# A change to a kernel

A Trainium2 kernel in raw Bass. Each change is traced through the code before it is run; then its result is given, and at the end why.

## The inputs

The reference program's inputs, by name, type and shape:

~~~text
x: float32 [3327, 128]
adj: float32 [3327, 3327]
L0_gnn_W: float32 [128, 128]
L0_gnn_b: float32 [128]
L1_gnn_cmt_weight: float32 [4096, 1]
L1_gnn_W: float32 [128, 128]
L1_gnn_a1: float32 [128, 1]
L1_gnn_a2: float32 [128, 1]
L2_gnn_node_weight: float32 [256, 128]
L2_gnn_node_bias: float32 [128]
L2_gnn_edge_weight: float32 [128, 128]
L2_gnn_edge_bias: float32 [128]
L3_gnn_gat_W: float32 [3, 128, 128]
L3_gnn_gat_a: float32 [3, 256, 1]
L3_gnn_edge_Wih: float32 [384, 128]
L3_gnn_edge_Whh: float32 [384, 128]
L3_gnn_edge_bih: float32 [384]
L3_gnn_edge_bhh: float32 [384]
L3_gnn_node_Wih: float32 [384, 128]
L3_gnn_node_Whh: float32 [384, 128]
L3_gnn_node_bih: float32 [384]
L3_gnn_node_bhh: float32 [384]
~~~

## The kernel

This version passes the check below. Parts that the changes do not touch are left out, as marked.

~~~python
from contextlib import ExitStack
import concourse.bass as bass
from concourse import mybir
from concourse.alu_op_type import AluOpType as ALU
ACT = mybir.ActivationFunctionType
AX = mybir.AxisListType
F32, BF16, F16, F8, I8, I32 = (mybir.dt.float32, mybir.dt.bfloat16, mybir.dt.float16, mybir.dt.float8e4,
                               mybir.dt.int8, mybir.dt.int32)
N, F = 3327, 128
P = 128
TILES = -(-N // P)
NP = TILES * P
GROUPS = TILES // 2
GW = 2 * P
CHUNKS = GROUPS
CW = 2 * GW
HEADS = 3
# ... lines 18 to 20 left out
MAX_WIDTH = 512
BLOCKS = [(o, min(MAX_WIDTH, NP - o)) for o in range(0, NP, MAX_WIDTH)]
NB = len(BLOCKS)
BT = MAX_WIDTH // P
G3 = 3 * F
VR = 6 * HEADS
# ... lines 27 to 31 left out
def program(nc, d, out):
    ctx = ExitStack()
    with ctx:
        def sb(name, shape, dt=F32):
            return ctx.enter_context(nc.sbuf_tensor(name, shape, dt))
        def sem(name):
            return ctx.enter_context(nc.semaphore(name))
        x = sb("x", [P, TILES, F])
        y = sb("y", [P, TILES, F])
        xT = sb("xT", [P, NP])
        es = sb("es", [P, TILES, F])
# ... lines 43 to 45 left out
        ring_flat = ring[:].rearrange("p c w -> p (c w)")
        arena = sb("arena", [P, TILES * NP // 4])
        def piece(space, at, width):
            return space[:, at:at + width]
        pos8 = arena[:].bitcast(F8).rearrange("p (t n) -> p t n", t=TILES)
        E = [piece(arena, k * NP, NP) for k in range(3)]
# ... lines 52 to 62 left out
        V = shared[:]
# ... lines 64 to 68 left out
        ub = sb("ub", [P, 2, MAX_WIDTH])
# ... lines 70 to 72 left out
        bench = sb("bench", [P, 4 * GW])
        stage = piece(bench, 0, 2 * GW).rearrange("p (a n) -> p a n", a=2)
# ... lines 75 to 81 left out
        ident = sb("ident", [P, P])
        nid = sb("nid", [P, P])
        ones = sb("ones", [P, P])
# ... lines 85 to 100 left out
        gru = sb("gru", [P, 4, G3])
        gb = sb("gb", [P, 2, 4, F])
# ... lines 103 to 107 left out
        rs, sd, D, dg, mn, fin, back, rz = (cols[:, k, :] for k in range(8))
# ... lines 109 to 123 left out
        MN = sb("MN", [P, TILES, HEADS])
# ... lines 125 to 128 left out
        ps = ctx.enter_context(nc.psum_tensor("ps", [P, 8, MAX_WIDTH], F32))
        ps_flat = ps[:].rearrange("p b n -> p (b n)")
        def UA(par):
            return ps[:, par, 0:GW]
# ... lines 133 to 188 left out
        pre_done = sem("pre_done")
        th_done = sem("th_done")
        gv = sem("gv")
        cand_done = sem("cand_done")
        n_done = sem("n_done")
        gru_done = sem("gru_done")
# ... lines 195 to 216 left out
        g3_done = sem("g3_done")
        g_out = sem("g_out")
# ... lines 219 to 228 left out
        e_exp = sem("e_exp")
        q_ready = sem("q_ready")
        row_used = sem("row_used")
# ... lines 232 to 238 stand in the diff
        fb_bc = sem("fb_bc")
        fb_leaky = sem("fb_leaky")
        fb_ve = sem("fb_ve")
        fb_ac = sem("fb_ac")
# ... lines 243 to 248 stand in the diff
                cells = space[:, 4 * F:16 * F].rearrange("p (k a f) -> p k a f", k=6, a=2)
# ... lines 250 to 256 stand in the diff
        R3 = R2 + NB * TILES
        RELU_TILES = list(range(2, TILES, 3))
        MIN_TILES = [t for t in range(TILES) if t not in RELU_TILES]
        def Z1(k):
            return ps[:, (7, 0, 1, 2, 3, 4, 5)[k % NB], :].rearrange("p (a n) -> p a n", a=2)
        SUMS = 3
# ... lines 263 to 268 stand in the diff
            with eng.Fori(0, (GROUPS - 3) // 2) as i:
                body(i * 2 + 2, 0, i + 1)
                body(i * 2 + 3, 1, i + 1)
# ... lines 272 to 282 left out
        def passed(eng, s):
            eng.sem_inc(s, 1)
        def ge(eng, s, value):
            if not isinstance(value, int) or value > 0:
                eng.wait_ge(s, value)
# ... lines 288 to 296 left out
        def _(sp):
            k = [(x[:], d["x"])]
            k += [(dst, d[name]) for dst, name in ((W0[:], "W0"), (W1[:], "W1"), (W1T, "W1T"), (a1, "a12"), (W2[:], "W2"),
                                                   (gW[:], "gW"), (gWT, "gWT"), (ga, "ga"), (gru[:], "gru"))]
# ... lines 301 to 309 stand in the diff
            def nat_load(t):
                if t == 3:
                    sp.wait_ge(wprod, 1)
# ... lines 313 to 315 left out
            sp.sem_inc(ring_free, CHUNKS)
# ... lines 317 to 385 left out
        def _(pool):
            g_ = nc.gpsimd
            g_.memset(ones[:], 1.0).then_inc(consts, 1)
# ... lines 389 to 393 left out
            g_.memset(gs[:], 0.0).then_inc(consts, 1)
            g_.affine_select(out=lone[:], in_=ones[:, 0:1], compare_op=ALU.is_ge, fill=0.0, base=1 - P,
                             pattern=[[0, 1]], channel_multiplier=1).then_inc(consts, 1)
            for c in range(WINDOWS):
                g_.memset(wcount[:, c:c + 1], float(WINDOWS - c)).then_inc(consts, 1)
                g_.memset(wdown[:, c:c + 1], float(c)).then_inc(consts, 1)
# ... lines 400 to 402 left out
            g_.tensor_scalar(nid[:], ident[:], -1.0, 1.0, ALU.mult, ALU.add).then_inc(consts, 1)
            pool.wait_ge(fade_done, 1)
            for t in range(TILES):
                g_.tensor_scalar(y[:, t], x[:, t], fade[:, t:t + 1], None, ALU.mult).then_inc(xp_done, 1)
            pool.wait_ge(xp_done, TILES)
            g_.tensor_copy(y[:, :, F - 1:F], fade[:, :, None]).then_inc(xp_done, 1)
            for b in range(NB):
                pool.wait_ge(ring_free, CHUNKS + R2 + (b + 1) * TILES)
                for t in tiles_of(b):
                    cut = pos8[:, t, t * P:(t + 1) * P]
                    g_.tensor_tensor(cut, cut, nid[:], ALU.mult, saturate=False).then_inc(cut8, 1)
            def negative_pattern(negative):
                if negative:
                    for n, b, t, o_, w in chunks():
                        if t // BT == b:
                            pool.wait_ge(nblock_in[n % 2], (n // 2 + 1) * 16)
                            cut = unb[:, n % 2, (t % BT) * P:(t % BT + 1) * P]
                            g_.tensor_tensor(cut, cut, nid[:], ALU.mult).then_inc(nblock_cut, 1)
            def ring_cuts(blocks):
                for b in blocks:
                    for t in tiles_of(b):
                        pool.wait_ge(ring_in[t % CHUNKS], ring_count(R3, b, t) * 16)
                        cut = ring[:, t % CHUNKS, (t % BT) * P:(t % BT + 1) * P]
                        g_.tensor_tensor(cut, cut, nid[:], ALU.mult).then_inc(cut_ring, 1)
# ... lines 427 to 429 left out
            def heads(general):
                if general:
                    return
                for n in range(HEADS * TILES):
                    t = n % TILES
                    pool.wait_ge(row_in[n % 3], (n // 3 + 1) * 16)
# ... lines 436 to 441 stand in the diff
            def copy_u(seq, g, par, scale=1.0, src=None):
                act.wait_ge(u_done, seq * GROUPS + g + 1)
                act.wait_ge(z_done, seq * GROUPS + g + (2 if is_(g, 0) else 1))
                return A_(ub[:, par, 0:GW], UA(par) if src is None else src, ACT.Copy, scale=scale)
            def roots(layer):
                act.wait_ge(mv_done, layer + 1)
                A_(std[:, :], var[:, :], ACT.Sqrt, bias=epsc[:], scale=1 / F).then_inc(root, 1)
            def turn_copies(first, banks, sums=None):
                for b, (o_, w) in enumerate(BLOCKS):
                    bank = banks[b % len(banks)]
                    act.wait_ge(turned, first + b + 1)
                    if sums is None:
                        A_(xT[:, o_:o_ + w], ps[:, bank, 0:w], ACT.Copy).then_inc(xT_done, 1)
# ... lines 455 to 460 left out
            for t in range(TILES):
# ... lines 462 to 464 left out
                A_(nat[t % 4], nat[t % 4], ACT.Copy, accum_out=rs[:, t:t + 1]).then_inc(summed, 1)
                act.wait_ge(summed, t + 1)
                A_(sd[:, t:t + 1], rs[:, t:t + 1], ACT.Sqrt, bias=ones[:, 0:1]).then_inc(sd_done, 1)
            groups(act, lambda g, par, n: copy_u(0, g, par, src=U0(g)).then_inc(u_out, 1))
            roots(0)
            turn_copies(0, range(4), xs7)
            act.wait_ge(small, GAP_READY)
            A_(fade, gap, ACT.Exp, scale=-ALPHA).then_inc(fade_done, 1)
            for b, (o_, w) in enumerate(BLOCKS):
                act.wait_ge(f1_done, NB)
                A_(rp[:, o_:o_ + w], ps[:, b, 0:w], ACT.Relu, bias=spans[:, 0:1]).then_inc(rp_done, 1)
            def layer2(general):
                if general:
                    for b, (o_, w) in enumerate(BLOCKS):
                        act.wait_ge(gl_mm, b + 1)
                        A_(shared[:, o_:o_ + w], ps[:, b, 0:w], ACT.Copy).then_inc(gl_bc, 1)
                    for t in range(TILES):
                        act.wait_ge(gl_ve, GL * t + 7)
                        A_(EL[0], EL[0], ACT.Exp, bias=zf[:, 1:2], accum_out=zf[:, 0:1]).then_inc(gl_ac, 1)
                        act.wait_ge(gl_pe, 9 * t + 8)
                        A_(ub[:, 0, 0:P], ps[:, 7, 0:P], ACT.Copy).then_inc(gl_ac, 1)
                    return
                for t in range(TILES):
                    if t in RELU_TILES:
# ... lines 489 to 491 left out
                        A_(EL[t % 4], rp[:], ACT.Relu, scale=-1.0, bias=gap[:, t:t + 1]).then_inc(relu1, 1)
                        act.wait_ge(relu1, RELU_TILES.index(t) + 1)
                        A_(EL[t % 4], EL[t % 4], ACT.Exp, scale=1 - ALPHA, bias=back[:, t:t + 1]).then_inc(exp1, 1)
# ... lines 495 to 515 left out
            for b, (o_, w) in enumerate(BLOCKS):
                par = b % 2
# ... lines 518 to 527 left out
            def gru_tanh(k, w):
                act.wait_ge(pre_done, k + 1)
                A_(w.pre, w.pre, ACT.Tanh, scale=0.5).then_inc(th_done, 1)
            def gru_cand(k, w):
                act.wait_ge(cand_done, k + 1)
                A_(w.n, w.cand, ACT.Tanh).then_inc(n_done, 1)
# ... lines 534 to 546 left out
            def sums_copy(b):
# ... lines 548 to 550 left out
                A_(binned[:, b % 2, 0:w], ps[:, b % 2, 0:w], ACT.Copy).then_inc(sw_out, 1)
            def point_copy(k, b, bank):
                o_, w = BLOCKS[b]
                act.wait_ge(mb_done, k * NB + b + 1)
                A_(tops[k][:, o_:o_ + w], ps[:, bank, 0:w], ACT.Copy).then_inc(mb_out, 1)
# ... lines 556 to 564 left out
            def heads(general):
                if general:
                    edge_cell(GROUPS - 1)
                    act.wait_ge(row_in[0], 16)
                    for k in range(HEADS):
                        for s in range(2):
                            for b, (o_, w) in enumerate(BLOCKS):
                                j = (k * 2 + s) * NB + b
                                act.wait_ge(fb_mm, j + 1)
                                A_(mbc_general[s][:, o_:o_ + w], ps[:, j % 2, 0:w], ACT.Copy).then_inc(fb_bc, 1)
                        with act.Fori(0, GROUPS) as g:
                            for tt in range(2):
# ... lines 577 to 579 left out
                                A_(E[1], E[1], ACT.Exp, bias=zf[:, 1:2], accum_out=zf[:, 0:1]).then_inc(fb_ac, 1)
                                act.wait_ge(fb_pe, i * 9 + 8)
                                passed(act, sync_passed)
                                A_(ub[:, 0, 0:P], ps[:, 7, 0:P], ACT.Copy).then_inc(fb_ac, 1)
                    return
                def weights(k, t):
# ... lines 586 to 588 left out
                    A_(E[n % 3], below[n % 3], ACT.Exp, bias=tt_[:, t * HEADS + k:t * HEADS + k + 1], scale=-WIN).then_inc(e_exp, 1)
                def sums_out(k):
                    for b, (o_, w) in enumerate(BLOCKS):
                        if b == 0:
                            act.wait_ge(row_used, (k + 1) * TILES)
                            ge(act, zh_done, k * NB)
                        A_(UT[:, o_:o_ + w], ps[:, b, 0:w], ACT.Copy).then_inc(ut_out, 1)
                for k in range(HEADS):
                    for t in range(TILES):
# ... lines 598 to 600 left out
                            point_copy(k + 1, POINTS.index(t), 7)
                        weights(k, t)
                        if (k, t) == (0, 1):
# ... lines 604 to 622 stand in the diff
            mm = nc.tensor.matmul
            pe.sem_inc(z_done, 2)
            pe.wait_ge(weights_in, W_ALL)
            mm(ps[:, 7, 0:2], lhsT=W1T, rhs=a1, start=True, stop=True)
            for k in range(HEADS):
                mm(ps[:, 7, 2 + 2 * k:4 + 2 * k], lhsT=gWT[:, k], rhs=ga[:, k], start=True, stop=True)
            pe.wait_ge(consts, CONSTS)
            final = mm(ps[:, 7, P:2 * P], lhsT=lone[:].to_broadcast([P, P]), rhs=W1[:], start=True, stop=True)
            final.then_inc(wprod, 1)
            def product(seq, g, par, w, Z):
                pe.wait_ge(u_out, seq * GROUPS + g + 1)
                pe.wait_ge(z_out, seq * GROUPS + g + (2 if is_(g, 0) else 1))
                for tt in range(2):
                    last = mm(Z(par)[:, tt], lhsT=ub[:, par, tt * P:(tt + 1) * P], rhs=w, start=True, stop=True)
                last.then_inc(z_done, 1)
            def turn(first, before, banks):
                for b, (o_, w) in enumerate(BLOCKS):
# ... lines 640 to 642 left out
                    for q in range(w // P):
                        last = nc.tensor.transpose(ps[:, banks[b % len(banks)], q * P:(q + 1) * P], x[:, o_ // P + q], ident[:])
                    last.then_inc(turned, 1)
# ... lines 646 to 660 left out
            pe.sem_inc(u_done, GROUPS)
            pe.wait_ge(small, MIN_READY)
            mm(ps[0:1, 7, 2 * P:3 * P], lhsT=fin[:, 0:1], rhs=ident[:], start=True, stop=True).then_inc(flag_row, 1)
# ... lines 664 to 671 left out
            for b, (o_, w) in enumerate(BLOCKS):
                mm(ps[:, b, 0:w], lhsT=w12[:, 0:1].to_broadcast([P, P]), rhs=xT[:, o_:o_ + w], start=True,
                   stop=True).then_inc(f1_done, 1)
                if b == 1:
                    pe.wait_ge(small, FM_READY)
# ... lines 677 to 680 left out
            def layer2(general):
                if general:
# ... lines 683 to 705 left out
                    pe.sem_inc(z_done, GROUPS)
# ... lines 707 to 722 left out
            def layer3(negative):
                def product3(b):
# ... lines 725 to 731 left out
                    for tt, t in enumerate(tiles_of(b)):
                        for k, (u, w) in enumerate(parts):
                            last = mm(ps[:, 6 + b % 2, tt * P:(tt + 1) * P], lhsT=u[:, b % 2, tt * P:(tt + 1) * P],
                                      rhs=W2[:, w], start=(k == 0), stop=(k == len(parts) - 1))
                    last.then_inc(z2_done, 1)
                for n, b, t, o_, w in chunks():
                    par = b % 2
# ... lines 739 to 748 left out
                    for k in range(2):
                        mm(ps[:, 2 + par, 0:w], lhsT=x16[:, t, k], rhs=pos8[:, t, o_:o_ + w], start=first and k == 0,
                           stop=final and k == 1)
                    if negative:
                        for k in range(2):
                            mm(ps[:, 4 + par, 0:w], lhsT=x16[:, t, k], rhs=nm16[:, n % 2, 0:w], start=first and k == 0,
                               stop=final and k == 1)
                    mm(ps[:, par, 0:w], lhsT=x[:, t], rhs=ring[:, t % CHUNKS, 0:w], start=first,
                       stop=final).then_inc(ring_free, 1)
                    if t == 4 and b:
# ... lines 759 to 779 stand in the diff
                    if b == 0:
                        pe.wait_ge(x_done, 2 * TILES + t + 1)
                    if t == 0:
                        ge(pe, u3_out, b - 1)
# ... lines 784 to 787 left out
                    mm(ps[:, b % 2, 0:w], lhsT=x[:, t], rhs=ring[:, t % CHUNKS, 0:w], start=(t == 0),
# ... lines 789 to 794 left out
            for t in range(TILES):
                last = mm(ps[:, 3, 6 * t:6 * t + 6], lhsT=xT[:, t * P:(t + 1) * P],
                          rhs=v6[:].rearrange("p a k -> p (a k)"), start=True, stop=True)
            last.then_inc(cols_done, 1)
            dense4(1, {4: lambda: edge_gates(0), 14: lambda: edge_gates(1)})
            def pattern_sums(negative):
                pe.wait_ge(small, GS_READY)
                pe.wait_ge(cut8, TILES)
                for b, (o_, w) in enumerate(BLOCKS):
                    ge(pe, v_out, b - 1)
                    for t in range(TILES):
                        q = 32 * (t % 4)
                        last = mm(ps[q:q + 32, 2 + b % 2, 0:w], lhsT=gs[:, t, 0:32], rhs=pos8[:, t, o_:o_ + w], start=(t < 4),
                                  stop=(t >= TILES - 4) and not negative)
                    if negative:
                        for t in range(TILES):
                            pe.wait_ge(nblock_mask, b * TILES + t + 1)
                            q = 32 * (t % 4)
                            last = mm(ps[q:q + 32, 2 + b % 2, 0:w], lhsT=gs[:, t, VR // 2:], rhs=nm16[:, t % 2, 0:w], start=False,
                                      stop=(t >= TILES - 4))
                            last.then_inc(nblock_used, 1)
                        pe.wait_ge(nblock_used, (b + 1) * TILES)
                        pe.sem_inc(v_done, 1)
                    else:
                        last.then_inc(v_done, 1)
            either(pe, pattern_sums, 0)
            pe.wait_ge(v_out, NB)
            for t in range(TILES):
                last = mm(ps[:, 2, HEADS * t:HEADS * (t + 1)], lhsT=V[:, t * P:(t + 1) * P], rhs=selE[:, 0:HEADS], start=True, stop=True)
            last.then_inc(raw_done, 1)
            def turn_maxima():
                pe.wait_ge(est, MX_READY)
                nc.tensor.transpose(ps[0:HEADS, 3, 0:P], mx3[:], ident[:]).then_inc(tiny, 1)
            def spread_maxima():
                pe.wait_ge(est, M0_READY)
                mm(ps[:, 3, P:P + HEADS], lhsT=ones[0:HEADS, :], rhs=dm[:], start=True, stop=True).then_inc(tiny, 1)
            def turn_range():
                pe.wait_ge(est, RANGE_READY)
                nc.tensor.transpose(ps[0:1, 3, 2 * P:3 * P], rmax[:], ident[:]).then_inc(tiny, 1)
            dense4(2, {2: turn_maxima, 4: spread_maxima, 8: turn_range, 12: lambda: edge_gates(2), 20: lambda: edge_gates(3)})
            def window_sums(b):
# ... lines 836 to 840 left out
                for t in range(TILES):
                    last = mm(ps[:, b % 2, 0:w], lhsT=wh[:, t], rhs=pos8[:, t, o_:o_ + w], start=(t == 0),
                              stop=(t == TILES - 1))
                last.then_inc(sw_done, 1)
            def turn_sums(b):
                pe.wait_ge(sw_out, b + 1)
                ge(pe, win_done, b - 1)
                for tt, t in enumerate(tiles_of(b)):
                    last = nc.tensor.transpose(ps[:, 2 + b % 2, tt * P:(tt + 1) * P], binned[:, b % 2, tt * P:(tt + 1) * P], ident[:])
                last.then_inc(sw_turned, 1)
            def spread_points(k, b, bank, before):
# ... lines 852 to 854 left out
                for tt, t in enumerate(tiles_of(b)):
                    last = mm(ps[:, bank, tt * P:(tt + 1) * P], lhsT=MN[:, t, k:k + 1].to_broadcast([P, P]), rhs=ident[:],
                              start=True, stop=True)
                last.then_inc(mb_done, 1)
# ... lines 859 to 876 left out
            def heads(general):
                if general:
# ... lines 879 to 881 left out
                    for k in range(HEADS):
                        for s in range(2):
                            sel = selE[:, k + s * HEADS:k + s * HEADS + 1].to_broadcast([P, P])
                            for b, (o_, w) in enumerate(BLOCKS):
# ... lines 886 to 889 left out
                                mm(ps[:, j % 2, 0:w], lhsT=sel, rhs=V[:, o_:o_ + w], start=True, stop=True).then_inc(fb_mm, 1)
                        with pe.Fori(0, GROUPS) as g:
                            for tt in range(2):
                                i = k * TILES + g * 2 + tt
                                pe.wait_ge(fb_ve, i * 18 + 11)
                                for b in range(NB):
                                    for q, t in enumerate(tiles_of(b)):
                                        last = nc.tensor.transpose(ps[:, b, q * P:(q + 1) * P], E[1][:, t * P:(t + 1) * P], ident[:])
                                    last.then_inc(fb_pe, 1)
                                pe.wait_ge(fb_ve, i * 18 + 18)
                                for t in range(TILES):
                                    last = mm(ps[:, 7, 0:P], lhsT=x[:, t], rhs=turned_general[:, t * P:(t + 1) * P], start=(t == 0),
                                              stop=(t == TILES - 1))
                                last.then_inc(fb_pe, 1)
                                pe.wait_ge(fb_ac, i * 2 + 2)
                                mm(ps[:, 7, P:2 * P], lhsT=ub[:, 0, 0:P], rhs=gW[:, k], start=True, stop=True).then_inc(fb_pe, 1)
                    return
                def head_product(k, b, bank):
                    pe.wait_ge(ut_out, k * NB + b + 1)
                    if bank == 7:
                        ge(pe, zh_out, k * NB + b)
                        pe.wait_ge(mb_out, min(k + 2, HEADS) * NB)
                    for tt, t in enumerate(tiles_of(b)):
                        last = mm(ps[:, bank, tt * P:(tt + 1) * P], lhsT=UT[:, t * P:(t + 1) * P], rhs=gW[:, k], start=True,
                                  stop=True)
                    last.then_inc(zh_done, 1)
                for k in range(HEADS):
                    for t in range(TILES):
                        n = k * TILES + t
                        pe.wait_ge(q_ready, n + 1)
                        for b, (o_, w) in enumerate(BLOCKS):
                            if t == 0 and k:
                                pe.wait_ge(ut_out, (k - 1) * NB + b + 1)
                            elif t == 0:
# ... lines 924 to 927 left out
                                if b == 4:
                                    pe.wait_ge(g_out, GROUPS)
                            last = mm(ps[:, b, 0:w], lhsT=x[:, t], rhs=E[n % 3][:, o_:o_ + w], start=(t == 0), stop=(t == TILES - 1))
                        last.then_inc(row_used, 1)
                        if k and 1 <= t <= NB:
                            head_product(k - 1, t - 1, 7)
                        if t + 4 in POINTS and k + 1 < HEADS:
                            if k:
                                pe.wait_ge(zh_out, k * NB)
# ... lines 937 to 953 stand in the diff
            node_gates(GROUPS - 1)
        @block.vector
        def _(ve):
            v = nc.vector
            steps = [0]
            def step(ins):
                ins.then_inc(small, 1)
                steps[0] += 1
                ve.wait_ge(small, steps[0])
            ve.sem_inc(z_out, 2)
            step(v.memset(epsc[:], EPS))
# ... lines 965 to 972 stand in the diff
            step(v.tensor_copy(W1x[:, F:F + 1], lone[:]))
            step(v.tensor_reduce(selE[:], selE4[:].rearrange("p a q -> p q a"), AX.X, ALU.add))
            step(v.tensor_copy(v6[:], ps[:, 7, 2:2 + 2 * HEADS].rearrange("p (k a) -> p a k", a=2)))
# ... lines 976 to 981 left out
            def scan(t):
                ve.wait_ge(summed, t + 1)
                v.tensor_reduce(mn[:, t:t + 1], nat[t % 4], AX.X, ALU.min)
                v.tensor_tensor(hb[:, t % 2], nat[t % 4][:, t * P:(t + 1) * P], ident[:], ALU.mult).then_inc(nat_used, 1)
# ... lines 986 to 992 left out
                v.tensor_reduce(dg[:, t:t + 1], hb[:, t % 2], AX.X, ALU.add).then_inc(diag_done, 1)
            def pattern(t):
                for b, (o_, w) in enumerate(BLOCKS):
                    n = t * NB + b
# ... lines 997 to 1007 stand in the diff
            ve.wait_ge(flag_row, 1)
            step(v.tensor_reduce(row[0:1, 0:1], ps[0:1, 7, 2 * P:3 * P], AX.X, ALU.min))
            v.tensor_scalar(flag[0:1, 0:1], row[0:1, 0:1], 0.0, None, ALU.is_lt).then_inc(flag_ready, 1)
# ... lines 1011 to 1128 left out
            def split_x(c):
                cut = slice(2 * c, 2 * c + 2)
                v.tensor_copy(x16[:, cut, 0], x[:, cut]).then_inc(x16_done, 1)
                ve.wait_ge(x16_done, 2 * c + 1)
                v.tensor_tensor(x16[:, cut, 1], x[:, cut], x16[:, cut, 0], ALU.subtract).then_inc(x16_done, 1)
# ... lines 1134 to 1176 left out
            step(v.tensor_copy(part[0], g6))
            step(v.tensor_tensor(gscr, g6, part[0], ALU.subtract))
            step(v.tensor_copy(part[1], gscr))
            step(v.tensor_tensor(gscr, gscr, part[1], ALU.subtract))
# ... lines 1181 to 1196 stand in the diff
                v.scalar_tensor_tensor(w.rh, w.pre[:, :, 0:F], 1.0, w.hn, ALU.add, ALU.mult).then_inc(gv, 1)
                ve.wait_ge(gv, k * 4 + 1)
                v.scalar_tensor_tensor(w.cand, w.rh, 0.5, w.inn, ALU.mult, ALU.add).then_inc(cand_done, 1)
            def gru_c(k, g, w, base):
                ve.wait_ge(n_done, k + 1)
                v.tensor_tensor(w.hm, x[:, 2 * g:2 * g + 2], w.n, ALU.subtract).then_inc(gv, 1)
                ve.wait_ge(gv, k * 4 + 2)
                v.scalar_tensor_tensor(w.rh, w.pre[:, :, F:2 * F], 1.0, w.hm, ALU.add, ALU.mult).then_inc(gv, 1)
                ve.wait_ge(gv, k * 4 + 3)
                v.scalar_tensor_tensor(w.hn, w.rh, 0.5, w.n, ALU.mult, ALU.add).then_inc(gv, 1)
                ve.wait_ge(gv, k * 4 + 4)
                for tt in range(2):
                    t = 2 * g + tt
# ... lines 1210 to 1216 stand in the diff
                if negative:
                    for n, b, t, o_, w in chunks():
                        if t // BT == b:
# ... lines 1220 to 1222 left out
                        ge(ve, nblock_used, n - 1)
# ... lines 1224 to 1228 left out
            def then(ins):
                ins.then_inc(est, 1)
# ... lines 1231 to 1314 left out
            def heads(general):
                if general:
                    edge_cell(GROUPS - 1)
                    ve.wait_ge(win_done, NB)
                    nthen = lambda ins: ins.then_inc(fb_ve, 1)
                    nthen(v.memset(zf[:, 3:4], 0.0))
                    for k in range(HEADS):
# ... lines 1322 to 1326 left out
                        with ve.Fori(0, GROUPS) as g:
                            for tt in range(2):
# ... lines 1329 to 1334 left out
                                cut = E[0][:, bass.ds(g * GW + tt * P, P)]
# ... lines 1336 to 1357 left out
                                if k == 0:
                                    nthen(v.tensor_scalar(tile(es, g * 2 + tt), z_, zf[:, 3:4], None, ALU.mult))
                                else:
# ... lines 1361 to 1366 stand in the diff
                    if t == 0:
                        ve.wait_ge(mb_out, (k + 1) * NB)
                    ge(ve, e_exp, n - 2)
# ... lines 1370 to 1376 left out
                def add_head(k, b, bank):
                    ve.wait_ge(zh_done, k * NB + b + 1)
                    for tt, t in enumerate(tiles_of(b)):
                        z_ = ps[:, bank, tt * P:(tt + 1) * P]
                        if k == 0:
                            op = v.tensor_scalar(es[:, t], z_, rzh[:, t, k:k + 1], None, ALU.mult)
                        else:
                            op = v.scalar_tensor_tensor(es[:, t], z_, rzh[:, t, k:k + 1], es[:, t], ALU.mult, ALU.add)
                    op.then_inc(zh_out, 1)
                lower(0)
                lower(1)
                for k in range(HEADS):
                    for t in range(TILES):
# ... lines 1390 to 1393 left out
                            edge_cell(GROUPS - 1)
                        if k and 2 <= t < 2 + NB:
                            add_head(k - 1, t - 2, 7)
# ... lines 1397 to 1437 stand in the diff
TT_READY = 16
WH_READY = 23
DOWN = 2.718281828459045 ** -64
TINY = 1e-37
FAINT = 1e-36
def kernel(**inputs):
    import numpy as np
    from concourse import bacc
    from concourse.bass_utils import run_bass_kernel_spmd
    def get(name):
        return np.asarray(inputs[name])
    pad = NP - N
    adj = np.pad(get("adj"), ((0, pad), (0, pad)))
# ... lines 1451 to 1453 left out
    heads = get("L3_gnn_gat_W")
    arrays = {
# ... lines 1456 to 1459 left out
        "W0": get("L0_gnn_W"),
        "b0": get("L0_gnn_b")[None],
        "W1": get("L1_gnn_W"),
        "W1T": get("L1_gnn_W").T,
        "a12": np.concatenate([get("L1_gnn_a1"), get("L1_gnn_a2")], axis=1),
        "W2": np.stack([get("L2_gnn_edge_weight"), get("L2_gnn_node_weight")[:F], get("L2_gnn_node_weight")[F:]], axis=1),
        "b2": np.stack([get("L2_gnn_node_bias"), get("L2_gnn_edge_bias")]),
# ... lines 1467 to 1475 stand in the diff
    d = {k[3:]: nc.dram_tensor(k, a.shape, mybir.dt.from_np(a.dtype), kind="ExternalInput").ap()
         for k, a in arrays.items()}
    out = nc.dram_tensor("out", (N, F), F32, kind="ExternalOutput").ap()
    program(nc, d, out)
    return run_bass_kernel_spmd(nc, [arrays], core_ids=[0]).results[0]["out"]
~~~

## The check

Each version is built for the chip and then run in the instruction-level simulator with its race detector on. The run must end, and the outputs must be finite and agree with the reference within bounds. A version can fail by a data race, a semaphore race, a deadlock, NaN or inf, wrong values, a read of memory that it has not written, or a refusal by the build. The simulator fills memory that was never written with NaN and refuses most reads of bytes that still belong to an earlier tile.

## Change 1, to the kernel above

~~~diff
--- before.py
+++ after.py
@@ -232,7 +232,6 @@
         ut_out = sem("ut_out")
         zh_done = sem("zh_done")
         zh_out = sem("zh_out")
-        es_done = sem("es_done")
         v_back = sem("v_back")
         fb_in = sem("fb_in")
         fb_mm = sem("fb_mm")
@@ -243,6 +242,8 @@
         fb_pe = sem("fb_pe")
         u7_done = sem("u7_done")
         u7_out = sem("u7_out")
+        hm_done = sem("hm_done")
+        nv = sem("nv")
         block = ctx.enter_context(nc.Block())
         class Cells:
             def __init__(self, space):
@@ -250,7 +251,11 @@
                 self.pre = space[:, 0:4 * F].rearrange("p (a f) -> p a f", a=2)
                 self.hn, self.inn, self.rh, self.cand, self.n, self.hm = (cells[:, k] for k in range(6))
         one_space = Cells(es_flat)
-        two_spaces = [Cells(ring_flat[:, 16 * F * par:16 * F * (par + 1)]) for par in range(2)]
+        three_spaces = [Cells(ring_flat[:, 16 * F * n:16 * F * (n + 1)]) for n in range(3)]
+        node_bias = gb[0:3, 1].rearrange("p a f -> p (a f)")
+        bias_parts = node_bias[:, 0:2 * F].bitcast(BF16)
+        ones16 = node_bias[:, 2 * F:2 * F + P // 2].bitcast(BF16)
+        part_, taken = (piece(bench, 2 * GW + n * GW, GW)[0:3].bitcast(BF16) for n in range(2))
         CONSTS = 6 + 2 * WINDOWS
         W_ALL = 16 * 19
         R2 = NB * TILES
@@ -263,6 +268,11 @@
         POINTS0 = {b: [] for b in range(NB)}
         POINTS0[SUMS + 1], POINTS0[SUMS + 2] = [0, 1, 2], [3, 4, 5, 6]
         POINTS = [13 + 2 * b for b in range(NB)]
+        LAST_BANKS = (7, 0, 1, 2, 3, 6, 4)
+        def NG(par):
+            return ps[:, 2 * par:2 * par + 2, :]
+        def NU(par):
+            return ps[:, 5, par * GW:(par + 1) * GW]
         def groups(eng, body):
             body(0, 0, 0)
             body(1, 1, 0)
@@ -301,9 +311,9 @@
             k += [(b0[:], d["b0"].to_broadcast([P, F])), (hb[:, 0], d["b2"][0:1].to_broadcast([P, F])),
                   (hb[:, 1], d["b2"][1:2].to_broadcast([P, F]))]
             for e in range(2):
-                k += [(gb[:, e, 0:3].rearrange("p a f -> p (a f)"), d["gbi"][e:e + 1].to_broadcast([P, G3])),
-                      (stage[:, e], d["gbh"][e:e + 1, 0:2 * F].to_broadcast([P, 2 * F])),
-                      (gb[:, e, 3], d["gbh"][e:e + 1, 2 * F:].to_broadcast([P, F]))]
+                k += [(gb[:, e, 1:4].rearrange("p a f -> p (a f)"), d["gbi"][e:e + 1].to_broadcast([P, G3])),
+                      (stage[:, e], d["gbh"][e:e + 1, F:].to_broadcast([P, 2 * F])),
+                      (gb[:, e, 0], d["gbh"][e:e + 1, 0:F].to_broadcast([P, F]))]
             assert 16 * len(k) == W_ALL
             for dst, src in k:
                 sp.dma_start(dst, src).then_inc(weights_in, 16)
@@ -436,6 +446,10 @@
                     cut = rows[n % 3][:, t * P:(t + 1) * P]
                     g_.tensor_tensor(cut, cut, nid[:], ALU.mult).then_inc(row_cut, 1)
             either(pool, heads, 2)
+            for g in range(GROUPS):
+                w = three_spaces[g % 3]
+                pool.wait_ge(n_done, GROUPS + g + 1)
+                g_.tensor_tensor(w.hm, x[:, 2 * g:2 * g + 2], w.n, ALU.subtract).then_inc(hm_done, 1)
         @block.scalar
         def _(act):
             A_ = nc.scalar.activation
@@ -604,19 +618,24 @@
                             edge_cell(GROUPS - 1)
                 sums_out(HEADS - 1)
             either(act, heads, 2)
-            def copies4(g):
+            def node_tanh(g):
+                act.wait_ge(g3_done, GROUPS + g + 1)
+                if g >= 3:
+                    act.wait_ge(gru_done, GROUPS + g - 2)
+                A_(three_spaces[g % 3].pre, NG(g % 2)[:, :, F:G3], ACT.Tanh, scale=0.5).then_inc(th_done, 1)
+            def node_cand(g):
+                gru_cand(GROUPS + g, three_spaces[g % 3])
+            for g in range(GROUPS):
                 act.wait_ge(u7_done, g + 1)
                 ge(act, g3_done, GROUPS + g - 1)
-                A_(ub[:, g % 2, 0:GW], UA(g % 2), ACT.Copy, scale=1.0 / HEADS).then_inc(u7_out, 1)
+                A_(ub[:, g % 2, 0:GW], NU(g % 2), ACT.Copy, scale=1.0 / HEADS).then_inc(u7_out, 1)
                 if g >= 2:
-                    gru_cand(GROUPS + g - 2, two_spaces[g % 2])
+                    node_cand(g - 2)
                 if g >= 1:
-                    gru_tanh(GROUPS + g - 1, two_spaces[1 - g % 2])
-            for g in range(GROUPS):
-                copies4(g)
-            gru_cand(2 * GROUPS - 2, two_spaces[1])
-            gru_tanh(2 * GROUPS - 1, two_spaces[0])
-            gru_cand(2 * GROUPS - 1, two_spaces[0])
+                    node_tanh(g - 1)
+            node_cand(GROUPS - 2)
+            node_tanh(GROUPS - 1)
+            node_cand(GROUPS - 1)
             roots(3)
         @block.tensor
         def _(pe):
@@ -759,21 +778,20 @@
                         product3(b - 1)
                 product3(NB - 1)
             either(pe, layer3, 0)
-            def gate_products(k, e, u, cut, xcut):
+            def gate_products(k, u, cut, xcut):
                 ge(pe, g_out, k - 1)
                 par = k % 2
                 for tt in range(2):
                     ut = u[:, cut + tt * P:cut + (tt + 1) * P]
                     ht = xT[:, xcut + tt * P:xcut + (tt + 1) * P]
                     gt = GT(par)[:, tt]
-                    mm(gt[:, G3:4 * F], lhsT=ht, rhs=gru[:, 2 * e + 1, 2 * F:], start=True, stop=True)
-                    mm(gt[:, 2 * F:G3], lhsT=ut, rhs=gru[:, 2 * e, 2 * F:], start=True, stop=True)
-                    mm(gt[:, 0:2 * F], lhsT=ut, rhs=gru[:, 2 * e, 0:2 * F], start=True, stop=False)
-                    last = mm(gt[:, 0:2 * F], lhsT=ht, rhs=gru[:, 2 * e + 1, 0:2 * F], start=False, stop=True)
+                    mm(gt[:, G3:4 * F], lhsT=ut, rhs=gru[:, 0, 2 * F:], start=True, stop=True)
+                    mm(gt[:, 0:G3], lhsT=ht, rhs=gru[:, 1], start=True, stop=False)
+                    last = mm(gt[:, F:G3], lhsT=ut, rhs=gru[:, 0, 0:2 * F], start=False, stop=True)
                 last.then_inc(g3_done, 1)
             def edge_gates(g):
                 pe.wait_ge(u3_out, g // 2 + 1)
-                gate_products(g, 0, ub[:, g // 2 % 2], g % 2 * GW, g * GW)
+                gate_products(g, ub[:, g // 2 % 2], g % 2 * GW, g * GW)
             def dense4(b, between):
                 o_, w = BLOCKS[b]
                 for t in range(TILES):
@@ -937,17 +955,28 @@
                             b = POINTS.index(t + 4)
                             spread_points(k + 1, b, 7, (k + 1) * NB + b)
                 for b in range(NB):
-                    head_product(HEADS - 1, b, (7, 0, 1, 2, 3, 4, 5)[b])
+                    head_product(HEADS - 1, b, LAST_BANKS[b])
             either(pe, heads, 2)
-            pe.wait_ge(es_done, 1)
             def node_gates(g):
                 pe.wait_ge(u7_out, g + 1)
-                gate_products(GROUPS + g, 1, ub[:, g % 2], 0, g * GW)
+                if g < 2:
+                    pe.wait_ge(zh_out, (HEADS - 1) * NB + 3 + 2 * g)
+                else:
+                    pe.wait_ge(cand_done, GROUPS + g - 1)
+                for tt in range(2):
+                    gt = NG(g % 2)[:, tt]
+                    ut = ub[:, g % 2, tt * P:(tt + 1) * P]
+                    ht = xT[:, g * GW + tt * P:g * GW + (tt + 1) * P]
+                    mm(gt[:, 0:4 * F], lhsT=ones16, rhs=bias_parts, start=True, stop=False)
+                    mm(gt[:, F:4 * F], lhsT=ut, rhs=gru[:, 2], start=False, stop=False)
+                    last = mm(gt[:, 0:G3], lhsT=ht, rhs=gru[:, 3], start=False, stop=True)
+                last.then_inc(g3_done, 1)
             for g in range(GROUPS):
+                pe.wait_ge(zh_out, (HEADS - 1) * NB + g // 2 + 1)
                 if g >= 2:
                     pe.wait_ge(u7_out, g - 1)
                 for tt in range(2):
-                    last = nc.tensor.transpose(ps[:, g % 2, tt * P:(tt + 1) * P], es[:, g * 2 + tt], ident[:])
+                    last = nc.tensor.transpose(NU(g % 2)[:, tt * P:(tt + 1) * P], es[:, g * 2 + tt], ident[:])
                 last.then_inc(u7_done, 1)
                 if g:
                     node_gates(g - 1)
@@ -965,8 +994,8 @@
             ve.wait_ge(weights_in, W_ALL)
             ve.wait_ge(consts, CONSTS)
             step(v.tensor_tensor(b2[:], hb[:, 0], hb[:, 1], ALU.add))
-            step(v.tensor_tensor(gb[:, :, 0:2].rearrange("p e a f -> p e (a f)"),
-                                 gb[:, :, 0:2].rearrange("p e a f -> p e (a f)"), stage, ALU.add))
+            step(v.tensor_tensor(gb[:, :, 1:3].rearrange("p e a f -> p e (a f)"),
+                                 gb[:, :, 1:3].rearrange("p e a f -> p e (a f)"), stage, ALU.add))
             ve.wait_ge(wprod, 1)
             step(v.tensor_copy(w12[:], ps[:, 7, 0:2]))
             step(v.tensor_tensor(W1x[:, 0:F], W1[:], ps[:, 7, P:2 * P], ALU.subtract))
@@ -997,11 +1026,24 @@
                     ve.wait_ge(ring_in[n % CHUNKS], (n // CHUNKS + 1) * 16)
                     v.tensor_scalar(pos8[:, t, o_:o_ + w], ring[:, n % CHUNKS, 0:w], 0.0, None, ALU.is_gt,
                                     saturate=False).then_inc(pos_done, 1)
+            def split_bias():
+                for n in range(3):
+                    step(v.tensor_copy(part_, node_bias))
+                    if n < 2:
+                        step(v.tensor_tensor(node_bias, node_bias, part_, ALU.subtract))
+                    mask = ident[0:3, n:n + 1]
+                    if n == 0:
+                        step(v.tensor_scalar(taken, part_, mask, None, ALU.mult))
+                    else:
+                        step(v.scalar_tensor_tensor(taken if n == 1 else bias_parts, part_, mask, taken, ALU.mult, ALU.add))
+                step(v.tensor_copy(ones16, ones[0:3, :]))
             scan(0)
             for t in range(TILES):
                 if t + 1 < TILES:
                     scan(t + 1)
                 pattern(t)
+                if t == 4:
+                    split_bias()
             ve.wait_ge(diag_done, TILES)
             step(v.tensor_reduce(fin[:, 0:1], mn[:, :], AX.X, ALU.min))
             check(steps[0], MIN_READY)
@@ -1181,16 +1223,16 @@
             step(v.tensor_copy(part[2], gscr))
             step(v.tensor_copy(gs[:, :, VR:VR + VR // 2], gs[:, :, 0:VR // 2]))
             check(steps[0], GS_READY)
-            def gru_a(k, e, w):
+            def gru_a(k, w):
                 ve.wait_ge(g3_done, k + 1)
-                ge(ve, gru_done, k if e == 0 else max(k - 1, GROUPS))
-                bias = gb[:, e].rearrange("p a f -> p (a f)")
+                ge(ve, gru_done, k)
+                bias = gb[:, 0].rearrange("p a f -> p (a f)")
                 gt = GT(k % 2)
                 def b_(lo, hi):
                     return bias[:, None, lo:hi].to_broadcast([P, 2, hi - lo])
-                v.tensor_tensor(w.pre, gt[:, :, 0:2 * F], b_(0, 2 * F), ALU.add).then_inc(pre_done, 1)
-                v.tensor_tensor(w.hn, gt[:, :, G3:4 * F], b_(G3, 4 * F), ALU.add)
-                v.tensor_tensor(w.inn, gt[:, :, 2 * F:G3], b_(2 * F, G3), ALU.add).then_inc(g_out, 1)
+                v.tensor_tensor(w.pre, gt[:, :, F:G3], b_(F, G3), ALU.add).then_inc(pre_done, 1)
+                v.tensor_tensor(w.hn, gt[:, :, 0:F], b_(0, F), ALU.add)
+                v.tensor_tensor(w.inn, gt[:, :, G3:4 * F], b_(G3, 4 * F), ALU.add).then_inc(g_out, 1)
             def gru_b(k, w):
                 ve.wait_ge(th_done, k + 1)
                 ve.wait_ge(g_out, k + 1)
@@ -1210,7 +1252,7 @@
                     op = v.scalar_tensor_tensor(y[:, t], w.hn[:, tt], dg[:, t:t + 1], base[:, t], ALU.mult, ALU.add)
                 op.then_inc(gru_done, 1)
             def edge_cell(g):
-                gru_a(g, 0, one_space)
+                gru_a(g, one_space)
                 gru_b(g, one_space)
                 gru_c(g, g, one_space, x)
             def negative_pattern(negative):
@@ -1361,6 +1403,7 @@
                                     nthen(v.scalar_tensor_tensor(tile(es, g * 2 + tt), z_, zf[:, 3:4], tile(es, g * 2 + tt), ALU.mult,
                                                                  ALU.add))
                     ve.wait_ge(fb_ve, HEADS * TILES * 18 + 1)
+                    ve.sem_inc(zh_out, HEADS * NB)
                     return
                 def lower(n):
                     k, t = divmod(n, TILES)
@@ -1397,41 +1440,51 @@
                 for b in range(NB):
                     if b == 0:
                         ve.wait_ge(zh_out, (HEADS - 1) * NB)
-                    add_head(HEADS - 1, b, (7, 0, 1, 2, 3, 4, 5)[b])
+                    add_head(HEADS - 1, b, LAST_BANKS[b])
                 ve.wait_ge(zh_out, HEADS * NB)
             either(ve, heads, 2)
-            ve.sem_inc(es_done, 1)
             def node_stats(g):
                 ve.wait_ge(gru_done, GROUPS + g + 1)
                 for tt in range(2):
                     op = v.bn_stats(stats[:, 2 * g + tt], y[:, 2 * g + tt])
                 op.then_inc(st_done, 1)
+            ncount = [0]
+            def nstep(ins):
+                ins.then_inc(nv, 1)
+                ncount[0] += 1
+                ve.wait_ge(nv, ncount[0])
+            def node_b(g):
+                w, gt = three_spaces[g % 3], NG(g % 2)
+                ve.wait_ge(th_done, GROUPS + g + 1)
+                if g >= 3:
+                    ve.wait_ge(gru_done, GROUPS + g - 2)
+                nstep(v.scalar_tensor_tensor(w.rh, w.pre[:, :, 0:F], 1.0, gt[:, :, 0:F], ALU.add, ALU.mult))
+                v.scalar_tensor_tensor(w.cand, w.rh, 0.5, gt[:, :, G3:4 * F], ALU.mult, ALU.add).then_inc(cand_done, 1)
             def node_c(g):
-                gru_c(GROUPS + g, g, two_spaces[g % 2], y)
-            def node_b(g):
-                gru_b(GROUPS + g, two_spaces[g % 2])
-            for g in range(GROUPS):
-                if g >= 2:
-                    node_c(g - 2)
-                if g >= 1:
-                    node_b(g - 1)
+                w = three_spaces[g % 3]
+                ve.wait_ge(hm_done, g + 1)
+                nstep(v.scalar_tensor_tensor(w.rh, w.pre[:, :, F:2 * F], 1.0, w.hm, ALU.add, ALU.mult))
+                nstep(v.scalar_tensor_tensor(w.hn, w.rh, 0.5, w.n, ALU.mult, ALU.add))
+                for tt in range(2):
+                    t = 2 * g + tt
+                    op = v.scalar_tensor_tensor(y[:, t], w.hn[:, tt], dg[:, t:t + 1], y[:, t], ALU.mult, ALU.add)
+                op.then_inc(gru_done, 1)
+            for g in range(GROUPS + 2):
+                if g < GROUPS:
+                    node_b(g)
+                if 1 <= g <= GROUPS:
+                    node_c(g - 1)
                 if g >= 2:
                     node_stats(g - 2)
-                gru_a(GROUPS + g, 1, two_spaces[g % 2])
-            node_c(GROUPS - 2)
-            node_b(GROUPS - 1)
-            node_stats(GROUPS - 2)
-            node_c(GROUPS - 1)
-            node_stats(GROUPS - 1)
             norm(3)
 def check(got, want):
     assert got == want, (got, want)
-MIN_READY = 9
-FM_READY = 16
-FR_READY = 18
-GAP_READY = 20
-XSB_READY = 25
-GS_READY = 37
+MIN_READY = 18
+FM_READY = 25
+FR_READY = 27
+GAP_READY = 29
+XSB_READY = 34
+GS_READY = 46
 MX_READY = 3
 M0_READY = 8
 RANGE_READY = 15
@@ -1467,9 +1520,10 @@
         "gW": heads.transpose(1, 0, 2),
         "gWT": heads.transpose(2, 0, 1),
         "ga": get("L3_gnn_gat_a").reshape(HEADS, 2, F).transpose(2, 0, 1),
-        "gru": np.stack([get(f"L3_gnn_{n}").T for n in ("edge_Wih", "edge_Whh", "node_Wih", "node_Whh")], axis=1),
+        "gru": np.stack([np.roll(get(f"L3_gnn_{n}").T, F if n.endswith("hh") else 0, axis=1)
+                         for n in ("edge_Wih", "edge_Whh", "node_Wih", "node_Whh")], axis=1),
         "gbi": np.stack([get("L3_gnn_edge_bih"), get("L3_gnn_node_bih")]),
-        "gbh": np.stack([get("L3_gnn_edge_bhh"), get("L3_gnn_node_bhh")]),
+        "gbh": np.stack([np.roll(get(f"L3_gnn_{n}_bhh"), F) for n in ("edge", "node")]),
     }
     nc = bacc.Bacc("TRN2", target_bir_lowering=False, num_devices=1)
     arrays = {f"in_{k}": np.ascontiguousarray(a) for k, a in arrays.items()}
~~~

### Trace

1. Hunks in order.
 - Semaphores: `es_done` goes; `hm_done` and `nv` come.
 - Spaces: `three_spaces` in `ring_flat`; `node_bias`, `bias_parts`, `ones16` inside `gb`; `part_`, `taken` in `bench`.
 - Banks: `LAST_BANKS`, `NG(par)` = banks 0-1 or 2-3, `NU(par)` = halves of bank 5.
 - SP: bias loads shifted by F.
 - Pool: `w.hm` for 13 groups.
 - ACT: tanh straight from `NG`, copy from `NU`.
 - PE: rolled edge gates, `LAST_BANKS`, bias by matmul, earlier transposes.
 - VE: `split_bias`, READY constants +9, rolled `gru_a`, `zh_out` increment in the general path, `node_b`/`node_c` pipeline.
 - Host: hidden weights and biases rolled by F.

2. Sizes. N=3327 gives TILES=26, NP=3328, GROUPS=13, NB=7. `three_spaces` ends at 3·16·128 = 6144 fp32 columns; the ring shows 13 chunks used 512 wide, 6656 columns, so it fits. `bias_parts` is 256 fp32 columns seen as 512 bf16. `ones16` is 64 seen as 128. `part_` and `taken` are 256 fp32 seen as 512 bf16, within `bench` columns 512 to 1023.

3. Roll. The host gives hidden weights [n, r, z]; input weights stay [r, z, n]. Edge: `gt[:, 0:G3]` takes hidden, `gt[:, F:G3]` adds input r and z, and `G3:4F` holds input n. `gru_a` reads pre at F:G3, hn at 0:F, inn at G3:4F. Biases: `gbi` goes to slots 1:4, hidden n to slot 0, hidden r and z are added to 1:3. These agree.

4. Do the start flags destroy anything? In the edge bank, the second matmul's start clears bits over the bank after the `G3:4F` product, but that product receives no further addition. In the node bank, the 512-column bias matmul starts first and both others use `start=False`, so every column accumulates. Columns 0:F (edge) and G3:4F (node) have no final `stop=True`. The Trainium skill's PSUM page says `last_mm` has no observable effect, so the values stand.

5. `split_bias`. n=0 takes 3 steps, n=1 takes 3, n=2 takes 2, plus `ones16` 1: total 9, matching 9→18, 16→25, 37→46. Row n of `taken` (for n=2, of `bias_parts`) receives part n through `ident[0:3, n:n+1]`. The last write to `bias_parts` overlaps `node_bias`, but its inputs are `part_` and `taken`, and `node_bias` is no longer needed. `ones16` lies past it. Summing three partitions with ones gives the bias back. Each step waits on `small`. Other tenants of the upper half of `bench` are in left-out lines.

6. `LAST_BANKS`: block 5 goes to bank 6, block 6 to bank 4. `head_product` waits `ut_out >= k * NB + b + 1`, so bank 4 has been copied by then. Bank 6 is outside banks 0 to 5, where the printed row copies read it least; if the edge gates used it, `edge_cell(GROUPS - 1)` was its last reader, and PE waited `g_out >= GROUPS` in the first head. VE uses the same list. Bank 5 was copied before `ut_out` reached 3·7-1=20, and head_product block 6 waits for 21, before any `NU` transpose.

7. Early start without `es_done`. Transpose group g needs block g//2; it waits `zh_out >= 14 + g//2 + 1`: 15 for g=0, 18 for g=6, 21 for g=12. Gates 0 wait for 17 (banks 7, 0, 1 drained), gates 1 for 19 (banks 2, 3). The general path adds 21 after waiting for `fb_ve`, so these waits are also met there.

8. `NG` reuse. Gates 2 wait `cand_done >= 14`, which is node_b(0)'s final read; ACT's tanh(0) preceded it through `th_done`. Gates 12 wait for 24, node_b(10). VE has one PSUM input in each instruction.

9. Cell reuse. tanh(3) and node_b(3) wait `gru_done >= 14`, node_c(0). That in turn followed `hm_done`, thus Pool's read of n and ACT's read of cand. Pool's `w.hm` write for group 3 follows n_done 17, hence the same chain. Pool's operands are SBUF only. This closes.

10. Deadlock? Middle trip g=6: PE transposes 6, then gates 5 need `u7_out` 6 and `cand_done` 17 (cell 3). ACT copies 6, does cand 4, tanh 5. VE does node_b(6), then node_c(5). Before node_b(6), node_c(3) is already issued and satisfied. At the tail ACT issues cand 11, tanh 12, cand 12, while VE's node_b(12), node_c(11), then node_c(12) follow. No cycle appears.

11. `ub` reuse: copy g waits `g3_done >= 13+g-1`, gates g-2. For copy 0, `u7_done` comes from PE after all edge gates, and matmuls complete in order.

12. `NU`: both parities share bank 5, columns 0:256 and 256:512. The removed transposes went to `ps[:, g % 2]`, and ACT read `UA(g % 2)`, separate banks. Can ACT read one half while PE writes the other? Take g=1. PE finishes transposes 0, raising `u7_done` to 1; ACT may begin copy 0 from columns 0:256. PE at g=1 waits `zh_out >= 15`, already true, and no `u7_out` wait since g<2. It writes columns 256:512 of the same bank. `node_gates(0)`, which waits `u7_out >= 1`, comes after those transposes. Nothing orders them.

13. Middle trip g=6: PE waits `u7_out >= 5` (copy 4 done), and gates 4 also asked only for 5. Copy 5 needs `u7_done >= 6` and `g3_done >= 17` (gates 3). Transposes 6 can therefore run beside copy 5. For g=12, transposes 12 can run beside copy 11 too. Bytes are disjoint, but all partitions of bank 5 are common.

14. The same PSUM page says a TensorE write and a ScalarE read in one bank and quadrant collide even at disjoint columns, with no arbitration, and that guards belong per bank and quadrant. No printed wait supplies one. If the race detector compares bytes alone, this is not seen.

15. Weighing: arithmetic, counts and cell reuse hold on the printed lines. The remaining hazard is the unordered bank-5 access of `A_(ub..., NU(g % 2), ...)` against the next group's transpose, met at g=1 and on almost every trip. The forecast is a PSUM bank conflict reported as a data race, with real doubt over whether disjoint halves are flagged.

Verdict before the run: it fails with a data race (chance of passing: 45 in 100).

### Result

The version failed with a data race.

~~~text
PsumBankConflict: PSUM bank conflict (core 0): PE WRITE(ps) and the earlier Activation READ(ps) both use PSUM bank 6, partitions 0-31, and nothing orders them: the earlier instruction is Activation instruction #340 and engine PE is only synchronized with Activation instructions through #339.
Prior Instruction I-3665 : ACT Activation out=[dt.float32@shared_set+3072:[[3328, 128], [1, 256]]] in=[dt.float32@ps_set+3072:[[4096, 128], [1, 256]], 0, 1, 0] func=ActivationFunctionType.Copy  update:S[ut_out]++1
Current Instruction I-11464 :  PE Matmult wait:S[ut_out]>=20 out=[dt.float32@ps_set+3072:[[4096, 128], [1, 128]]] in=[dt.float32@gW_set+256:[[384, 128], [1, 128]], dt.float32@shared_set+2560:[[3328, 128], [1, 128]]] start_tensor_calc=True stop_tensor_calc=True tile_size=(128, 128) tile_position=(0, 0) 
~~~

## Trying a fix

PE's matmul reads `UT` column 2560, so it is block 5 of the last head. It writes `ps` at 3072, bank 6, after `ut_out >= 20`. ACT's read there is block 6's row sum in `sums_out`, columns 3072 to 3327, the 21st `ut_out`. With NB=7, row sums fill banks 0 to 6, contrary to step 6; the order 6, 4 in `LAST_BANKS` set the fault off. Block b's wait covers banks 0 to b, so block 5 must take bank 4 and block 6 can take bank 6; a longer wait would only hold block 5 back. Steps 12 to 14 hold: `NU` puts ACT's copy beside PE's next transpose in bank 5. Parity needs its own bank or a longer `u7_out` wait. Bank 7 is drained at `zh_out >= 15`, already awaited; bank 4 or 6 would need a later count.

~~~diff
--- before.py
+++ after.py
@@ -269,9 +269,9 @@
         POINTS0[SUMS + 1], POINTS0[SUMS + 2] = [0, 1, 2], [3, 4, 5, 6]
         POINTS = [13 + 2 * b for b in range(NB)]
-        LAST_BANKS = (7, 0, 1, 2, 3, 6, 4)
+        LAST_BANKS = (7, 0, 1, 2, 3, 4, 6)
         def NG(par):
             return ps[:, 2 * par:2 * par + 2, :]
         def NU(par):
-            return ps[:, 5, par * GW:(par + 1) * GW]
+            return ps[:, 5 + 2 * par, 0:GW]
         def groups(eng, body):
             body(0, 0, 0)
~~~

Block 5 waits for `ut_out >= 20` and block 6 for `ut_out >= 21`, so banks 4, 5 and 6 are copied before their new writers. Transposes 0 and 1 find banks 5 and 7 free, and `u7_out >= g - 1` guards each later reuse. `NG` still waits for blocks 1 to 4, and no count changes. In the general path `zh_out` follows the last bank-7 read. The remaining risk is a fault in the node pipeline, which the run never reached, or in a left-out user of `ring_flat`. Chance of passing: 83 in 100.

The patched version passed the check.

The pass confirms that the new `LAST_BANKS` order removes the reported fault; the patched version was not run on a chip. It cures that fault, adds no wait and gives up no part of the change. The `NU` hunk was not run alone, so the check did not prove it needed. "block 5 must take bank 4" is too strong as a consequence of the wait alone, which also covers bank 5; but `NU(0)` writes bank 5 from `zh_out >= 15` on, so block 5 could take that bank only if `NU` moved or waited longer. The forecast's general-path claim about bank 7 rests partly on left-out lines.

## Why change 1 failed

The deciding rule, stated by the message, is that accesses of two engines to one bank and partitions must be ordered. The kernel before the change kept it with `(7, 0, 1, 2, 3, 4, 5)`: each block after the first took the bank below its own number, already copied. A chip can be harmed too, when the two accesses meet in time: the bytes overlap, and the Trainium skill's PSUM page says that such collisions raise an error and return wrong data.

The trace in hindsight. Right outcome, wrong cause: the trace blamed bank 5 in steps 12 to 15, while the reported pair is in bank 6.

Step 6 decided the miss. "Bank 6 is outside banks 0 to 5, where the printed row copies read it least" looks at six banks where seven blocks have one each. Its edge-gate clause rested on the left-out `GT`.

Step 15's "The remaining hazard is the unordered bank-5 access" is therefore false, as is its claim that counts "hold on the printed lines".

Steps 12 and 13 do hold: no printed wait orders the two halves of bank 5. By the rule in step 14 that is a second fault on a chip. The first fault stopped the run before it, and the patched version gives each parity its own bank, so whether the check flags disjoint columns stays open.

To carry over. When a change reassigns output banks while another engine is still draining accumulators from them, list for each block the bank's last reader and the semaphore value that its read produces, and compare that with the value the new writer waits for.
